# A change to a kernel

A Trainium2 kernel in raw Bass for eight cores. Each change is traced through the code before it is run; then its result is given, and at the end why.

## The inputs

From the reference program:

~~~python
kernel_name = 'mk_prb_d1_jaxref_r4_2d4126'
~~~

The reference program's inputs, by name, type and shape, before any split over the cores:

~~~text
L0_attn_x: float32 [8, 512, 256]
L0_attn_W_q: float32 [256, 256]
L0_attn_b_q: float32 [256]
L0_attn_W_k: float32 [256, 256]
L0_attn_b_k: float32 [256]
L0_attn_W_v: float32 [256, 256]
L0_attn_b_v: float32 [256]
L0_attn_W_o: float32 [256, 256]
L0_attn_b_o: float32 [256]
L0_attn_rel_k_table: float32 [5, 16]
L0_attn_rel_v_table: float32 [5, 16]
L0_ffn_W_r: float32 [256, 256]
L0_ffn_W_k: float32 [256, 256]
L0_ffn_W_v: float32 [256, 256]
L0_ffn_mu_r: float32 [256]
L0_ffn_mu_k: float32 [256]
~~~

## The kernel

This version passes the check below. Parts that the changes do not touch are left out, as marked.

~~~python
from contextlib import ExitStack
import numpy as np
import concourse.bass as bass
from concourse import mybir
F32 = mybir.dt.float32
F16 = mybir.dt.float16
ALU = mybir.AluOpType
AX = mybir.AxisListType
ACT = mybir.ActivationFunctionType
CORES = 8
P = 128
SEQ, E = 512, 256
HEADS, HD = 16, 16
CH = E // P
TB = SEQ // P
GROUP = 4
NG = HEADS // GROUP
PAIRS = HEADS // 2
SCALE = 0.25
M_UNIT = 64.0
TWO_UNITS = float(np.full(2, M_UNIT, np.float16).view(np.float32)[0])
MASKED = -1e30
EPS = 1e-5
M_ROW = 3 * HD
APART = 64
KEY_AT = [768, 0, 512, 384]
HEAD_COLS = 1280
STACK_ROWS = 64
SETS = [(pair, 1) for pair in range(PAIRS)]
SET_OF = list(range(PAIRS))
EARLY_SETS = 2
SHIFT = 112
(B_Q, B_K, B_V, REL_0, REL_1, REL_2, MU_R, MU_K, REL_V0) = range(0, 18, 2)
COLS = 18
WARM_UP = 12
STEPS = 64
LAST = 112
FIRST_FILL = 24
FILLS = [[(0, 0)], [(3, 384), (1, 0)], [(2, 0)]]
FILL_AT = [0, 3, 6]
EXP_AT = [0, 1, 3, 4, 6]
PV_AT = {0: 0, 2: 1, 3: 3, 5: 2}
PV_ORDER = [0, 1, 3, 2]
PE_AT = {
    1: [("proj", 0, 1, 0)], 3: [("proj", 0, 1, 1)], 5: [("proj", 1, 1, 0)], 7: [("proj", 1, 1, 1)],
    9: [("pairs", 0, 0)], 10: [("pairs", 0, 1)], 11: [("pairs", 0, 2)], 12: [("pairs", 0, 3), ("v", 0)],
    13: [("v", 1)], 14: [("v", 2)], 16: [("v", 4)], 17: [("v", 5)], 18: [("v", 6)],
    15: [("v", 3), ("m", 0)], 19: [("v", 7)], 20: [("m", 1)],
    21: [("pairs", 1, 0)], 22: [("pairs", 1, 1)], 23: [("pairs", 1, 2)], 24: [("pairs", 1, 3)],
    26: [("m", 2)], 34: [("m", 3)], 42: [("m", 4)], 52: [("m", 5)], 58: [("m", 6)], 66: [("m", 7), ("gate", 0)],
    27: [("ffn_k", 0, 0)], 28: [("ffn_k", 0, 1)], 32: [("ffn_k", 1, 0)], 33: [("ffn_k", 1, 1)],
    49: [("heads", 0)], 67: [("heads", 1)], 81: [("heads", 2)],
    68: [("gate", 1), ("gate", 2)], 70: [("gate", 3)], 72: [("gate", 4)], 73: [("gate", 5)],
    74: [("gate", 6)], 75: [("gate", 7)],
    76: [("ffn_v", 0)], 78: [("ffn_v", 1)], 79: [("ffn_v", 2)], 80: [("ffn_v", 3)], 82: [("ffn_v", 4)],
    84: [("yT", 0)], 85: [("ffn_v", 5)],
    95: [("ffn_v", 6), ("ffn_v", 7), ("heads", 3)], 96: [("o", 0)], 97: [("yT", 1)], 98: [("o", 1)],
    99: [("o", 2)], 100: [("o", 3)],
}
ACT_AT = {
    4: [("take_k", 1)], 6: [("mask_pair", 2)], 8: [("take_q", 1), ("take_k_near", 1)],
    10: [("band", 0), ("mask_pair", 3)],
    16: [("m_row", 0), ("band_exp", 0), ("v", 0)],
    19: [("v", 1)], 21: [("m_row", 1), ("band_exp", 1)],
    25: [("band", 1)],
    27: [("m_row", 2)], 28: [("band_exp", 2)], 29: [("relu", 0)], 34: [("relu", 1)],
    35: [("m_row", 3)], 36: [("band_exp", 3)],
    43: [("m_row", 4)], 44: [("band_exp", 4)], 47: [("oT", 0)], 53: [("m_row", 5)], 54: [("band_exp", 5)],
    59: [("m_row", 6)], 60: [("band_exp", 6)], 63: [("oT", 1)], 67: [("m_row", 7)], 68: [("band_exp", 7)],
    76: [("tanh", 0)], 77: [("tanh", 1)], 80: [("oT", 2)],
    88: [("yT", 0)], 94: [("oT", 3)], 98: [("yT", 1)],
}
DVE_AT = {
    12: [("beside", 0, 0)], 13: [("beside", 0, 1), ("settle", 0)], 14: [("shift", 0)], 16: [("settle", 1)], 17: [("shift", 1)],
    24: [("settle", 2)], 25: [("shift", 2)], 27: [("beside", 1, 0)], 28: [("beside", 1, 1)],
    32: [("settle", 3)], 33: [("shift", 3)],
    30: [("square", 0)], 35: [("square", 1)],
    40: [("settle", 4)], 41: [("shift", 4)],
    48: [("settle", 5)], 49: [("shift", 5)],
    50: [("denom", 0)], 52: [("invert", 0)], 53: [("normalise", 0)],
    56: [("settle", 6)], 57: [("shift", 6)],
    64: [("settle", 7), ("shift", 7)],
    72: [("denom", 1)], 74: [("invert", 1)], 75: [("normalise", 1)],
    84: [("denom", 2)], 86: [("invert", 2)], 87: [("normalise", 2)], 88: [("ffn", 0)],
    99: [("denom", 3)], 100: [("invert", 3)], 101: [("normalise", 3)], 102: [("yT_end",)], 103: [("ffn", 1)],
    104: [("out", 0)], 105: [("out", 1)],
}
def mixer_block(nc, x, w_qk_in, w_rest_in, cols_in_dram, rows_in_dram, out):
    with ExitStack() as ctx:
        def sb(name, shape, dt=F32):
            return ctx.enter_context(nc.sbuf_tensor(name, shape, dt))
        def sem(name):
            return ctx.enter_context(nc.semaphore(name))
        x_nat = sb("x_nat", [P, TB, E])
        w_qk = sb("w_qk", [P, 2, CH, E])
        w_rest = sb("w_rest", [P, 5, CH, E])
        cols = sb("cols", [P, COLS])
        rows = sb("rows", [P, E + 3 * HD])
        w_v, w_o = w_rest[:, 0], w_rest[:, 4]
        b_o_all = rows[:, 0:E]
# ... lines 101 to 119 left out
        q_pair = sb("q_pair", [P, 4, SEQ], F16)
        q_stack = sb("q_stack", [P, PAIRS, SEQ], F16)
        k_stack = sb("k_stack", [P, PAIRS, SEQ], F16)
        split_q = [nc.dram_tensor(f"split_q{c}", (2 * P, SEQ), F16, kind="Internal").ap() for c in range(CH)]
        split_k = [nc.dram_tensor(f"split_k{c}", (2 * P, SEQ), F16, kind="Internal").ap() for c in range(CH)]
        band = [sb(f"band{c}", [P, TB, 2, 8]) for c in range(CH)]
        beside = [sb(f"beside{c}", [P, TB, 8]) for c in range(CH)]
        mx = [sb(f"mx{s}", [P, 2 * n, TB]) for s, (_, n) in enumerate(SETS)]
        m16 = [sb(f"m16_{s}", [P, 2 * n, TB], F16) for s, (_, n) in enumerate(SETS)]
        mT = [sb(f"mT{s}", [2 * n * TB, P], F16) for s, (_, n) in enumerate(SETS)]
        band_arg = sb("band_arg", [P, 2, HEADS, TB])
        band_exp = sb("band_exp", [P, 2, HEADS, TB])
        band_sum = [sb(f"band_sum{g}", [P, GROUP, TB]) for g in range(NG)]
        band_a, band_b = sb("band_a", [P, TB, GROUP, HD]), sb("band_b", [P, TB, GROUP, HD])
        band_v = [sb(f"band_v{g}", [P, TB, GROUP, HD]) for g in range(NG)]
        v0 = sb("v0", [P, TB, HEADS, 2 * HD])
        v_own, v_next, v_prev = (sb(n, [P, TB, E]) for n in ("v_own", "v_next", "v_prev"))
        oT = [sb(f"oT{g}", [P, SEQ]) for g in range(NG)]
        denom, inv = ([sb(f"{n}{g}", [P, TB, GROUP]) for g in range(NG)] for n in ("denom", "inv"))
        num = [sb(f"num{g}", [P, TB, GROUP, HD]) for g in range(NG)]
        y = xn
        yT = sb("yT", [P, CH, SEQ])
        dx, xr, xk = (sb(n, [P, CH, SEQ]) for n in ("dx", "xr", "xk"))
        ffn_act = sb("ffn_act", [P, CH, SEQ])
        gate = dx[:, :, :].rearrange("p c n -> p (c n)").rearrange("p (t n) -> p t n", n=E)
        w_sum = sb("w_sum", [P, TB, E])
        result = w_sum
        probs = [sb(f"probs{i}", [P, GROUP, HEAD_COLS]) for i in (1, 0)][::-1]
        qf, kf = sb("qf", [P, CH, SEQ]), sb("kf", [P, CH, SEQ])
        k_own, k_prev = sb("k_own", [P, CH, SEQ]), sb("k_prev", [P, CH, SEQ])
        band_prod = sb("band_prod", [P, CH, 2, SEQ])
        def psum(name, *shape):
            return ctx.enter_context(nc.psum_tensor(name, [P, *shape], F32))
        bank = [psum(f"bank{i}", SEQ) for i in range(3)]
        fill_banks = psum("fill_banks", 3, SEQ)
        bank += [fill_banks[:, i, :] for i in range(3)] + [psum(f"bank{i}", SEQ) for i in (6, 7)]
        max_bank, fill_bank, o_bank, turn = bank[0:3], bank[3:6], bank[6], bank[7]
        xn_bank = {(0, 0): bank[6], (1, 0): bank[7], (0, 1): bank[5], (1, 1): bank[1]}
        proj_bank = {(0, 0): bank[4], (1, 0): bank[5], (0, 1): bank[6], (1, 1): bank[7]}
        ffn_k_bank, gate_bank, ffn_v_bank, attn_bank, y_bank = (
            (o_bank, o_bank), (bank[0], bank[1]), (bank[2], bank[0]), (bank[1], bank[2]), (bank[3], turn))
        x_in = [sem(f"x_in{j}") for j in range(2)]
        w_in = [sem(f"w_{n}_in") for n in ("k", "q", "v", "ffn_o")]
        stack_ends, ones_ready = sem("stack_ends"), sem("ones_ready")
        cols_in, rows_in = sem("cols_in"), sem("rows_in")
        warm_ready, ident_ready, consts_ready, cols_ready, rows_ready = (
            sem(n) for n in ("warm_ready", "ident_ready", "consts_ready", "cols_ready", "rows_ready"))
        stats_made, aggr_made, roots_made, rstd_made, xn_made, xn_turned = (
            sem(n) for n in ("stats_made", "aggr_made", "roots_made", "rstd_made", "xn_made", "xn_turned"))
        xf_act, xf_dve = sem("xf_act"), sem("xf_dve")
        proj_made = [sem("k_made"), sem("q_made")]
        kh_made, kf_made, qf_made, qh_made, q_masked, q_masked_act = (
            sem(n) for n in ("kh_made", "kf_made", "qf_made", "qh_made", "q_masked", "q_masked_act"))
        k_near_made = sem("k_near_made")
        low_made, split_stored, stack_loaded = sem("low_made"), [], []
        for c in range(CH):
            split_stored.append([sem(f"stored_{n}{c}") for n in ("kh", "qh", "kl", "ql")])
            stack_loaded.append(sem(f"stack_loaded{c}"))
        prod_made, pairs_summed, band_taken, beside_made = (
            sem(n) for n in ("prod_made", "pairs_summed", "band_taken", "beside_made"))
        max_scored = [sem("first_max_scored"), sem("second_max_scored")]
        max_taken, m_rounded, m_turned, m_copied, band_shifted, band_exped = (
            sem(n) for n in ("max_taken", "m_rounded", "m_turned", "m_copied", "band_shifted",
                             "band_exped"))
        m_row = [sem(f"m_row{s}") for s in range(len(SETS))]
        v_made, v_taken, v_sides_made, v_shifted = (
            sem(n) for n in ("v_made", "v_taken", "v_sides_made", "v_shifted"))
        scored = [sem("first_scored"), sem("second_scored")]
        probs_made, probs_masked, o_added, o_taken = (
            sem(n) for n in ("probs_made", "probs_masked", "o_added", "o_taken"))
        band_step, band_values, heads_turned, heads_taken, denom_made, inv_made, y_made = (
            sem(n) for n in ("band_step", "band_values", "heads_turned", "heads_taken", "denom_made", "inv_made",
                             "y_made"))
        y_turned, yT_stored, yT_end_stored, attn_made, summed = (
            sem(n) for n in ("y_turned", "yT_stored", "yT_end_stored", "attn_made", "summed"))
        dx_made, xk_made, xr_made, ffn_k_made, relu_made, squared, gate_made, tanh_made = (
            sem(n) for n in ("dx_made", "xk_made", "xr_made", "ffn_k_made", "relu_made", "squared", "gate_made",
                             "tanh_made"))
        ffn_v_made, ffn_taken, residual_made, ffn_added = (
            sem(n) for n in ("ffn_v_made", "ffn_taken", "residual_made", "ffn_added"))
        out_stored = sem("out_stored")
        def heads_of(s):
            first, n = SETS[s]
            return 2 * first, 2 * (first + n)
        def in_chunk(s):
            lo, hi = heads_of(s)
            return lo // 8, slice(lo % 8, lo % 8 + hi - lo)
        block = ctx.enter_context(nc.Block())
        @block.sync
        def _(sp):
            x_rows = x.rearrange("(t p) e -> p t e", p=P)
            for j in range(2):
                sp.dma_start(x_nat[:, 2 * j:2 * j + 2, :], x_rows[:, 2 * j:2 * j + 2, :]).then_inc(x_in[j], 16)
            for n in (1, 0):
                sp.dma_start(w_qk[:, n], w_qk_in[:, n]).then_inc(w_in[n], 16)
            sp.dma_start(cols[:, :], cols_in_dram).then_inc(cols_in, 16)
            sp.dma_start(rows[:, :], rows_in_dram).then_inc(rows_in, 16)
            sp.wait_ge(x_in[0], 16)
            sp.wait_ge(x_in[1], 16)
            sp.dma_start(w_rest[:, 0:1], w_rest_in[:, 0:1]).then_inc(w_in[2], 16)
            sp.wait_ge(w_in[0], 16)
            sp.wait_ge(w_in[1], 16)
            sp.dma_start(w_rest[:, 1:5], w_rest_in[:, 1:5]).then_inc(w_in[3], 16)
            def store(c, n, src, dst, half, ready, value):
                sp.wait_ge(ready, value)
                sp.dma_start(dst[c][P * half:P * (half + 1), :], src[:, c, :]).then_inc(split_stored[c][n], 16)
            def load(c, stored, stack, src, slab, first, halves):
                for n in stored:
                    sp.wait_ge(split_stored[c][n], 16)
                rows = src[c].rearrange("(l b e i) t -> b l e (i t)", l=2, b=2, i=4)
                for b in range(2):
                    at = APART * b + HD * slab
                    sp.dma_start(stack[at:at + HD * halves, 4 * c:4 * c + 4, :].rearrange("p i t -> p (i t)"),
                                 rows[b, first:first + halves]).then_inc(stack_loaded[c], 16)
            def stores(c):
                store(c, 0, kh, split_k, 0, kh_made, c + 1)
                store(c, 1, qh, split_q, 0, qh_made, c + 1)
                store(c, 2, kl, split_k, 1, low_made, 2 * c + 1)
                store(c, 3, ql, split_q, 1, low_made, 2 * c + 2)
            def loads(c):
                load(c, (0,), k_stack, split_k, 0, 0, 1)
                load(c, (1,), q_stack, split_q, 2, 0, 1)
                load(c, (0, 2), k_stack, split_k, 1, 0, 2)
                load(c, (1, 3), q_stack, split_q, 0, 0, 2)
            def store_m(s):
                sp.wait_ge(m_copied, s + 1)
                sp.dma_start(q_stack[M_ROW::APART, s, :].rearrange("b (t q) -> b t q", q=P),
                             mT[s][:, :]).then_inc(m_row[s], 16)
            sp.wait_ge(stack_ends, 2)
            stores(0)
            loads(0)
            stores(1)
            loads(1)
            store_m(EARLY_SETS)
            sp.wait_ge(v_sides_made, 2)
            sp.wait_ge(consts_ready, 5)
            sp.dma_start(v_prev[1:SHIFT + 1, :, :], v_next[0:SHIFT, :, :]).then_inc(v_shifted, 16)
            sp.dma_start(v_prev[SHIFT + 1:P, :, :], v_next[SHIFT:P - 1, :, :]).then_inc(v_shifted, 16)
            sp.dma_start(v_prev[0:1, 1:TB, :], v_next[P - 1:P, 0:TB - 1, :]).then_inc(v_shifted, 16)
            for s in range(EARLY_SETS + 1, len(SETS)):
                store_m(s)
            out_rows = out.rearrange("(t p) e -> p t e", p=P)
            for j in range(2):
                sp.wait_ge(summed, j + 1)
                sp.dma_start(out_rows[:, 2 * j:2 * j + 2, :], result[:, 2 * j:2 * j + 2, :]).then_inc(out_stored, 16)
            sp.wait_ge(out_stored, 32)
        @block.gpsimd
        def _(pool):
# ... lines 268 to 300 left out
            def low_halves(c):
                for whole, high, low, made, high_made in ((kf, kh, kl, kf_made, kh_made), (qf, qh, ql, qf_made, qh_made)):
                    pool.wait_ge(made, c + 1)
                    pool.wait_ge(high_made, c + 1)
                    nc.gpsimd.tensor_tensor(low[:, c, :], whole[:, c, :], high[:, c, :], ALU.subtract).then_inc(low_made, 1)
            def band_products(c):
                pool.wait_ge(k_near_made, 2 * c + 2)
                pool.wait_ge(qf_made, c + 1)
                nc.gpsimd.tensor_tensor(band_prod[:, c, 0, :], k_own[:, c, :], qf[:, c, :], ALU.mult)
                nc.gpsimd.tensor_tensor(band_prod[:, c, 1, 1:SEQ], k_prev[:, c, 0:SEQ - 1], qf[:, c, 1:SEQ],
                                        ALU.mult).then_inc(prod_made, 1)
            def value_sides(dst, rel):
                wide = [P, TB * HEADS, HD]
                nc.gpsimd.tensor_tensor(dst[:, :, :].rearrange("p t (h d) -> p (t h) d", d=HD),
                                        v0[:, :, :, 0:HD].rearrange("p t h d -> p (t h) d"),
                                        rel[:, :].unsqueeze(1).to_broadcast(wide), ALU.add).then_inc(v_sides_made, 2)
            def mask(pair, j, fills):
                pool.wait_ge(probs_made, fills)
                width = P if j == TB - 1 else P + 1
                part = probs[pair // 2 % 2][:, 2 * (pair % 2):2 * (pair % 2) + 2, KEY_AT[j]:KEY_AT[j] + width]
                nc.gpsimd.affine_select(out=part, in_=part, compare_op=ALU.is_ge, fill=0.0, base=-2,
                                        pattern=[[0, 2], [1, width]], channel_multiplier=-1).then_inc(probs_masked, 1)
            def mask_pair(pair):
                for j, fills in ((0, 2), (1, 4), (3, 4), (2, 5)):
                    mask(pair, j, 5 * pair + fills)
# ... lines 326 to 345 left out
            def residual(j):
                w = slice(2 * j, 2 * j + 2)
                nc.gpsimd.tensor_tensor(w_sum[:, w, :], x_nat[:, w, :], b_o_all.unsqueeze(1).to_broadcast([P, 2, E]),
                                        ALU.add).then_inc(residual_made, 1)
            def add_ffn(j):
                w = slice(2 * j, 2 * j + 2)
                pool.wait_ge(ffn_taken, j + 1)
                pool.wait_ge(residual_made, j + 1)
                nc.gpsimd.tensor_tensor(w_sum[:, w, :], w_sum[:, w, :], gate[:, w, :], ALU.add).then_inc(ffn_added, 1)
            residual(0)
            residual(1)
# ... lines 357 to 378 left out
        def _(act):
# ... lines 380 to 386 left out
            for j in range(2):
                act.wait_ge(xn_turned, j + 1)
                at = 1 + 2 * P * j
                nc.scalar.activation(xf[:, 0, at:at + 2 * P], xn_bank[0, j][:, 0:2 * P], ACT.Copy).then_inc(xf_act, 1)
            def take_k(c):
                act.wait_ge(proj_made[0], c + 1)
                act.wait_ge(cols_ready, 6)
                for dst, made in ((kh, kh_made), (kf, kf_made)):
                    nc.scalar.activation(dst[:, c, :], proj_bank[0, c][:, :], ACT.Identity,
                                         bias=k_bias[:, c:c + 1]).then_inc(made, 1)
            def take_k_near(c):
                for dst, bias in ((k_own, k_own_bias), (k_prev, k_prev_bias)):
                    nc.scalar.activation(dst[:, c, :], proj_bank[0, c][:, :], ACT.Identity,
                                         bias=bias[:, c:c + 1]).then_inc(k_near_made, 1)
            def take_q(c):
                act.wait_ge(proj_made[1], c + 1)
                act.wait_ge(cols_in, 16)
                for dst, made in ((qh, qh_made), (qf, qf_made)):
                    nc.scalar.activation(dst[:, c, :], proj_bank[1, c][:, :], ACT.Identity,
                                         bias=cols[:, B_Q + c:B_Q + c + 1]).then_inc(made, 1)
            def take_band(c):
                act.wait_ge(pairs_summed, c + 1)
                nc.scalar.activation(band[c][:, :, :, :].rearrange("p t a h -> p (t a h)"), turn[:, 0:2 * 8 * TB],
                                     ACT.Copy).then_inc(band_taken, 1)
            def mask_pair(i):
                nc.scalar.activation(q_pair[:, i, :], qh[:, 0, :], ACT.Copy, scale=pair_ones[:, i:i + 1]).then_inc(q_masked_act, 1)
            def take_v(j):
                act.wait_ge(v_made, j + 1)
                nc.scalar.activation(v0[:, 2 * j:2 * j + 2, :, 0:HD], fill_bank[j][:, :].rearrange("p (t h d) -> p t h d", t=2, d=HD),
                                     ACT.Copy).then_inc(v_taken, 1)
            def take_m(s):
                lo, hi = heads_of(s)
                act.wait_ge(m_turned, s + 1)
                nc.scalar.activation(mT[s][:, :], turn[0:(hi - lo) * TB, 0:P // 2].bitcast(F16), ACT.Copy).then_inc(m_copied, 1)
                if s < EARLY_SETS:
                    act.wait_ge(m_copied, s + 1)
                    nc.scalar.dma_start(q_stack[M_ROW::APART, s, :].rearrange("b (t q) -> b t q", q=P),
                                        mT[s][:, :]).then_inc(m_row[s], 16)
            def exp_band(s):
                lo, hi = heads_of(s)
                act.wait_ge(band_shifted, s + 1)
                nc.scalar.activation(band_exp[:, :, lo:hi, :], band_arg[:, :, lo:hi, :], ACT.Exp,
                                     scale=SCALE).then_inc(band_exped, 1)
            def take_oT(g):
                act.wait_ge(o_added, g + 1)
                nc.scalar.activation(oT[g][:, :], o_bank[:, :], ACT.Copy).then_inc(o_taken, 1)
            def take_yT(c):
                act.wait_ge(y_turned, 2 + c)
                tokens = slice(0, SEQ // (1 + c))
                nc.scalar.activation(yT[:, c, tokens], y_bank[1 - c][:, tokens], ACT.Identity, bias=v_bias[:, c:c + 1]).then_inc(yT_stored, 1)
            def relu(c):
                act.wait_ge(ffn_k_made, c + 1)
                nc.scalar.activation(ffn_act[:, c, :], ffn_k_bank[c][:, :], ACT.Relu, scale=0.5).then_inc(relu_made, 1)
            def tanh(j):
                act.wait_ge(gate_made, j + 1)
                nc.scalar.activation(gate[:, 2 * j:2 * j + 2, :].rearrange("p t n -> p (t n)"), gate_bank[j][:, :],
                                     ACT.Tanh, scale=0.5).then_inc(tanh_made, 1)
            def exp_fill(pair, f):
                g, first = pair // 2, 2 * (pair % 2)
                if f == 0 and pair % 2 == 0 and g >= 2:
                    act.wait_ge(o_added, g - 1)
                if f == 4:
                    act.wait_ge(scored[0], 3 * pair + 3)
                    act.wait_ge(scored[1], 3 * pair + 3)
                    dst = probs[g % 2][:, first:first + 2, KEY_AT[2]:KEY_AT[2] + 2 * P]
                    src = fill_banks[:, 1:3, 0:2 * P]
                else:
                    b, j = f % 2, f // 2
                    act.wait_ge(scored[b], 3 * pair + 1 + j)
                    dst, src = probs[g % 2][:, first + b, KEY_AT[j]:KEY_AT[j] + SEQ], fill_bank[f % 3][:, :]
                nc.scalar.activation(dst, src, ACT.Exp, scale=SCALE).then_inc(probs_made, 1)
            jobs = dict(take_k=take_k, take_k_near=take_k_near, take_q=take_q, band=take_band, mask_pair=mask_pair, v=take_v, m_row=take_m,
                        band_exp=exp_band, oT=take_oT, yT=take_yT, relu=relu, tanh=tanh)
            take_q(0)
            take_k(0)
            take_k_near(0)
            act.wait_ge(ones_ready, 2)
            act.wait_ge(qh_made, 1)
            mask_pair(1)
            for n in range(LAST):
                for job, *args in ACT_AT.get(n, ()):
                    jobs[job](*args)
                pair, at = (n - FIRST_FILL) // 8, (n - FIRST_FILL) % 8
                if 0 <= pair < PAIRS and at in EXP_AT:
                    exp_fill(pair, EXP_AT.index(at))
        @block.vector
        def _(dve):
            dve.wait_ge(ident_ready, 2)
            by_channel = ident[:, :].rearrange("p (b d i) -> p i b d", b=2, i=4)
            nc.vector.tensor_reduce(head_ones[:, :].rearrange("p (i b) -> p i b", b=2), by_channel, AX.X, ALU.add).then_inc(ones_ready, 1)
            nc.vector.tensor_reduce(pair_ones[:, :], by_channel, AX.XY, ALU.add).then_inc(ones_ready, 1)
            for j in range(2):
                dve.wait_ge(x_in[j], 16)
                for t in (2 * j, 2 * j + 1):
                    last = nc.vector.bn_stats(stats[:, t, :], x_nat[:, t, :])
                last.then_inc(stats_made, 1)
                dve.wait_ge(stats_made, j + 1)
                for t in (2 * j, 2 * j + 1):
                    last = nc.vector.bn_aggr(mean_var[:, t, :], stats[:, t, :])
                last.then_inc(aggr_made, 1)
# ... lines 487 to 494 left out
            for j in range(2):
                dve.wait_ge(xn_turned, j + 1)
                at = 1 + 2 * P * j
                nc.vector.tensor_copy(xf[:, 1, at:at + 2 * P], xn_bank[1, j][:, 0:2 * P]).then_inc(xf_dve, 1)
            def mix(c, dst, rest, made):
                dve.wait_ge(dx_made, c + 1)
                nc.vector.scalar_tensor_tensor(dst[:, c, :], dx[:, c, :], rest[:, c:c + 1], xf[:, c, 1:SEQ + 1], ALU.mult,
                                               ALU.add).then_inc(made, 1)
# ... lines 503 to 514 left out
            def near_max(c, step):
                if step == 0:
                    dve.wait_ge(band_taken, c + 1)
                    made = nc.vector.tensor_tensor(beside[c][:, :, :], band[c][:, :, 0, :], band[c][:, :, 1, :], ALU.max)
                else:
                    dve.wait_ge(beside_made, 2 * c + 1)
                    made = nc.vector.tensor_scalar(beside[c][:, :, :], beside[c][:, :, :], -1.0 / M_UNIT, None, ALU.mult)
                made.then_inc(beside_made, 1)
            def settle(s):
                c, eight = in_chunk(s)
                first, n = SETS[s]
                dve.wait_ge(max_taken, 8 * (first + n))
                dve.wait_ge(beside_made, 2 * c + 2)
                nc.vector.scalar_tensor_tensor(m16[s][:, :, :], mx[s][:, :, :], -1.0 / M_UNIT,
                                               beside[c][:, :, eight].rearrange("p t h -> p h t"),
                                               ALU.mult, ALU.min).then_inc(m_rounded, 1)
            def shift_band(s):
                c, eight = in_chunk(s)
                lo, hi = heads_of(s)
                dve.wait_ge(m_rounded, s + 1)
                for a in range(2):
                    last = nc.vector.scalar_tensor_tensor(band_arg[:, a, lo:hi, :], m16[s][:, :, :], M_UNIT,
                                                          band[c][:, :, a, eight].rearrange("p t h -> p h t"),
                                                          ALU.mult, ALU.add)
                last.then_inc(band_shifted, 1)
            def take_heads(g):
                src = turn[:, :].rearrange("p (t h d) -> p t h d", t=TB, h=GROUP)
                dve.wait_ge(heads_turned, g + 1)
                dve.wait_ge(band_values, g + 1)
                nc.vector.tensor_tensor(denom[g][:, :, :], src[:, :, :, HD], band_sum[g][:, :, :].rearrange("p h t -> p t h"),
                                        ALU.add).then_inc(denom_made, 1)
                nc.vector.tensor_tensor(num[g][:, :, :, :], src[:, :, :, 0:HD], band_v[g][:, :, :, :],
                                        ALU.add).then_inc(heads_taken, 1)
            def invert(g):
                dve.wait_ge(denom_made, g + 1)
                nc.vector.reciprocal(inv[g][:, :, :], denom[g][:, :, :]).then_inc(inv_made, 1)
            def normalise(g):
                dve.wait_ge(inv_made, g + 1)
                dve.wait_ge(heads_taken, g + 1)
                nc.vector.tensor_tensor(y[:, :, GROUP * g * HD:GROUP * (g + 1) * HD].rearrange("p t (h d) -> p t h d", d=HD),
                                        num[g][:, :, :, :], inv[g][:, :, :].unsqueeze(3).to_broadcast([P, TB, GROUP, HD]),
                                        ALU.mult).then_inc(y_made, 1)
            def take_yT_end():
                dve.wait_ge(y_turned, 4)
                tokens = slice(SEQ // 2, SEQ)
                nc.vector.tensor_scalar(yT[:, 1, tokens], turn[:, tokens], v_bias[:, 1:2], None, ALU.add).then_inc(yT_end_stored, 1)
            def square(c):
                dve.wait_ge(relu_made, c + 1)
                nc.vector.scalar_tensor_tensor(ffn_act[:, c, :], ffn_k_bank[c][:, :], 0.0, ffn_act[:, c, :], ALU.max,
                                               ALU.mult).then_inc(squared, 1)
            def take_ffn(j):
                dve.wait_ge(ffn_v_made, j + 1)
                dve.wait_ge(tanh_made, j + 1)
                half = gate[:, 2 * j:2 * j + 2, :].rearrange("p t n -> p (t n)")
                nc.vector.scalar_tensor_tensor(half, half, 1.0, ffn_v_bank[j][:, :], ALU.add, ALU.mult).then_inc(ffn_taken, 1)
            def take_out(j):
                dve.wait_ge(attn_made, j + 1)
                dve.wait_ge(ffn_added, j + 1)
                w = slice(2 * j, 2 * j + 2)
                nc.vector.tensor_tensor(result[:, w, :].rearrange("p t n -> p (t n)"), attn_bank[j][:, :],
                                        w_sum[:, w, :].rearrange("p t n -> p (t n)"), ALU.add).then_inc(summed, 1)
            jobs = dict(beside=near_max, settle=settle, shift=shift_band, denom=take_heads, invert=invert,
                        normalise=normalise, yT_end=take_yT_end, square=square, ffn=take_ffn, out=take_out)
            for n in range(LAST):
                if n < STEPS:
# ... lines 580 to 583 left out
                    nc.vector.tensor_tensor_reduce(out=max_bank[n % 3][:, 0:width], in0=max_bank[n % 3][:, 0:width],
                                                   in1=key_mask[:, SEQ - width:SEQ], scale=1.0, scalar=MASKED,
                                                   op0=ALU.add, op1=ALU.max,
                                                   accum_out=mx[s][:, 2 * (pair - SETS[s][0]) + b, qb:qb + 1]).then_inc(max_taken, 1)
                for job, *args in DVE_AT.get(n, ()):
                    jobs[job](*args)
        @block.tensor
        def _(pe):
# ... lines 592 to 603 left out
            pe.wait_ge(xf_dve, 2)
            def project(n, c, ci):
                if ci == 0 and c == 0:
                    pe.wait_ge(w_in[n], 16)
                last = nc.tensor.matmul(proj_bank[n, c][:, :], w_qk[:, n, ci, P * c:P * (c + 1)], xf[:, ci, 1:SEQ + 1],
                                        start=(ci == 0), stop=(ci == CH - 1))
                if ci == CH - 1:
                    last.then_inc(proj_made[n], 1)
            def values(i):
                t, ci = i // CH, i % CH
                if i == 0:
                    pe.wait_ge(w_in[2], 16)
                    pe.wait_ge(k_near_made, 2)
                    pe.wait_ge(qf_made, 1)
                last = nc.tensor.matmul(fill_bank[t // 2][:, E * (t % 2):E * (t % 2 + 1)], xf[:, ci, 1 + P * t:1 + P * (t + 1)],
                                        w_v[:, ci, :], start=(ci == 0), stop=(ci == CH - 1))
                if i % 4 == 3:
                    last.then_inc(v_made, 1)
            def sum_pairs(c, t):
                if t == 0:
                    pe.wait_ge(prod_made, c + 1)
                    pe.wait_ge(consts_ready, 3)
                    pe.wait_ge(ones_ready, 2)
                    pe.wait_ge(*TURN_FREE["pairs", c])
                for a in range(2):
                    at = 8 * (2 * t + a)
                    last = nc.tensor.matmul(turn[:, at:at + 8], band_prod[:, c, a, P * t:P * (t + 1)], head_ones[:, 0:8],
                                            start=True, stop=True)
                if t == TB - 1:
                    last.then_inc(pairs_summed, 1)
            TURN_FREE = {
                ("m", 0): (band_taken, 1), ("m", 1): (m_copied, 1), ("m", 2): (band_taken, 2), ("m", 3): (m_copied, 3),
                ("m", 4): (m_copied, 4), ("m", 5): (heads_taken, 1), ("m", 6): (m_copied, 6), ("m", 7): (m_copied, 7),
                ("pairs", 0): (qf_made, 2), ("pairs", 1): (m_copied, 2), ("heads", 0): (m_copied, 5), ("heads", 1): (m_copied, 8),
                ("heads", 2): (heads_taken, 2), ("y", 0): (heads_taken, 3), ("heads", 3): (yT_stored, 1), ("y", 1): (heads_taken, 4),
            }
            def turn_m(s):
                n = SETS[s][1]
                pe.wait_ge(m_rounded, s + 1)
                pe.wait_ge(*TURN_FREE["m", s])
                if s == 0:
                    pe.wait_ge(ident_ready, 3)
                nc.tensor.transpose(turn[0:2 * n * TB, 0:P // 2].bitcast(F16), m16[s][:, :, :].rearrange("p h t -> p (h t)"),
                                    ident16[:, :]).then_inc(m_turned, 1)
            def turn_heads(g):
                pe.wait_ge(o_taken, g + 1)
                pe.wait_ge(*TURN_FREE["heads", g])
                for t in range(TB):
                    last = nc.tensor.transpose(turn[:, P * t:P * (t + 1)], oT[g][:, P * t:P * (t + 1)], ident[:, :])
                last.then_inc(heads_turned, 1)
            def turn_y(c):
                pe.wait_ge(y_made, 2 * c + 2)
                for j in range(2):
                    if c == 1 and j == 0:
                        pe.wait_ge(probs_made, 5 * PAIRS - 1)
                    else:
                        pe.wait_ge(*TURN_FREE["y", c])
                    for t in (2 * j, 2 * j + 1):
                        last = nc.tensor.transpose((y_bank[0] if c == 1 and j == 0 else turn)[:, P * t:P * (t + 1)],
                                                   y[:, t, P * c:P * (c + 1)], ident[:, :])
                    last.then_inc(y_turned, 1)
            def ffn_keys(c, ci):
                if ci == 0:
                    pe.wait_ge(*((k_near_made, 4) if c == 0 else (squared, 1)))
                    pe.wait_ge(xk_made, CH)
                    pe.wait_ge(w_in[3], 16)
                last = nc.tensor.matmul(ffn_k_bank[c][:, :], w_rest[:, 1, ci, P * c:P * (c + 1)], xk[:, ci, :],
                                        start=(ci == 0), stop=(ci == CH - 1))
                if ci == CH - 1:
                    last.then_inc(ffn_k_made, 1)
            def gates(i):
                t, ci = i // CH, i % CH
                if i == 0:
                    pe.wait_ge(xr_made, CH)
                    pe.wait_ge(max_taken, STEPS)
                last = nc.tensor.matmul(gate_bank[t // 2][:, E * (t % 2):E * (t % 2 + 1)],
                                        xr[:, ci, P * t:P * (t + 1)], w_rest[:, 2, ci, :], start=(ci == 0), stop=(ci == CH - 1))
                if i % 4 == 3:
                    last.then_inc(gate_made, 1)
            def ffn_values(i):
                t, ci = i // CH, i % CH
                if i == 0:
                    pe.wait_ge(squared, 2)
                if i == 4:
                    pe.wait_ge(tanh_made, 1)
                last = nc.tensor.matmul(ffn_v_bank[t // 2][:, E * (t % 2):E * (t % 2 + 1)],
                                        ffn_act[:, ci, P * t:P * (t + 1)], w_rest[:, 3, ci, :], start=(ci == 0), stop=(ci == CH - 1))
                if i % 4 == 3:
                    last.then_inc(ffn_v_made, 1)
            def project_out(i):
                ci, j = i // 2, i % 2
                if ci == 0:
                    pe.wait_ge(*((tanh_made, 2) if j == 0 else (ffn_taken, 1)))
                if j == 0:
                    pe.wait_ge(yT_stored, ci + 1)
                elif ci == 1:
                    pe.wait_ge(yT_end_stored, 1)
                for t in (2 * j, 2 * j + 1):
                    last = nc.tensor.matmul(attn_bank[j][:, E * (t % 2):E * (t % 2 + 1)], yT[:, ci, P * t:P * (t + 1)],
                                            w_o[:, ci, :], start=(ci == 0 and t % 2 == 0), stop=(ci == CH - 1),
                                            skip_group_check=True)
                if ci == CH - 1:
                    last.then_inc(attn_made, 1)
            def max_scores(n):
                pair, qb = n // 8, TB - 1 - n % 8 // 2
                qs, ks = slice(P * qb, P * (qb + 1)), slice(0, P * (qb + 1))
                if n == 0:
                    pe.wait_ge(kh_made, 1)
                if n == STEPS // 2:
                    pe.wait_ge(stack_loaded[1], 16 * 8)
                if n < STEPS // 2 and n % 8 == 0:
                    pe.wait_ge(*((q_masked, 1) if pair == 0 else (q_masked_act, pair)))
                for b in range(2):
                    if n + b >= 3:
                        pe.wait_ge(max_taken, n + b - 2)
                    if pair < 4:
                        rows = slice(APART * b, APART * (b + 1))
                        query, keys = q_pair[rows, pair, qs], kh[rows, 0, ks]
                    else:
                        rows = slice(APART * b, APART * b + M_ROW)
                        query, keys = q_stack[rows, pair, qs], k_stack[rows, pair, ks]
                    nc.tensor.matmul(max_bank[(n + b) % 3][:, ks], query, keys, start=True, stop=True).then_inc(max_scored[b], 1)
            def fill(pair, f):
                if f == 0:
                    pe.wait_ge(stack_loaded[pair // 4], 16 * 8)
                    pe.wait_ge(m_row[pair], 16)
                    if pair == 0:
                        pe.wait_ge(v_taken, 2)
                if pair > 0 or f > 0:
                    pe.wait_ge(probs_made, 5 * pair + f if f == 0 else 5 * pair + f + 1)
                for j, col in FILLS[f]:
                    for b in range(2):
                        rows = slice(APART * b, APART * b + STACK_ROWS)
                        last = nc.tensor.matmul(fill_bank[(2 * f + b) % 3][:, col:col + SEQ - P * j],
                                                k_stack[rows, pair, P * j:P * (j + 1)], q_stack[rows, pair, P * j:SEQ],
                                                start=True, stop=True)
                        if (j, col) == FILLS[f][-1]:
                            last.then_inc(scored[b], 1)
            def weigh_values(g, j):
                pe.wait_ge(probs_masked, 8 * g + 5 + PV_ORDER.index(j))
                if j == PV_ORDER[0]:
                    if g == 0:
                        pe.wait_ge(squared, 2)
                        pe.wait_ge(consts_ready, 4)
                    else:
                        pe.wait_ge(o_taken, g)
                for i in range(GROUP):
                    last = nc.tensor.matmul(o_bank[32 * i:32 * (i + 1), P * j:SEQ], v0[:, j, GROUP * g + i, :],
                                            probs[g % 2][:, i, KEY_AT[j]:KEY_AT[j] + SEQ - P * j], start=(j == PV_ORDER[0]),
                                            stop=(j == PV_ORDER[-1]), skip_group_check=True)
                if j == PV_ORDER[-1]:
                    last.then_inc(o_added, 1)
            jobs = dict(proj=project, v=values, pairs=sum_pairs, m=turn_m, heads=turn_heads, yT=turn_y,
                        ffn_k=ffn_keys, gate=gates, ffn_v=ffn_values, o=project_out)
            for n, c, ci in ((1, 0, 0), (1, 0, 1), (0, 0, 0), (0, 0, 1)):
                project(n, c, ci)
            for n in range(LAST):
                if n < STEPS and n % 2 == 0:
                    max_scores(n)
                pair, at = (n - FIRST_FILL) // 8, (n - FIRST_FILL) % 8
                if 0 <= pair < PAIRS and at in FILL_AT:
                    fill(pair, FILL_AT.index(at))
                g, at = (n - FIRST_FILL) // 16 - 1, (n - FIRST_FILL) % 16
                if 0 <= g < NG and at in PV_AT:
                    weigh_values(g, PV_AT[at])
                for job, *args in PE_AT.get(n, ()):
                    jobs[job](*args)
def kernel(L0_attn_x, L0_attn_W_q, L0_attn_b_q, L0_attn_W_k, L0_attn_b_k, L0_attn_W_v, L0_attn_b_v, L0_attn_W_o,
           L0_attn_b_o, L0_attn_rel_k_table, L0_attn_rel_v_table, L0_ffn_W_r, L0_ffn_W_k, L0_ffn_W_v, L0_ffn_mu_r,
           L0_ffn_mu_k):
    import concourse.bacc as bacc
    from concourse.bass_utils import run_bass_kernel_spmd
    def by_channel(w):
        return np.asarray(w).reshape(CH, P, E).transpose(1, 0, 2)
    def column(v):
        return np.asarray(v).reshape(CH, P).T
    apart = np.arange(E).reshape(CH, PAIRS // CH, 2, HD).transpose(0, 2, 3, 1).reshape(-1)
    w_qk = np.stack([by_channel(np.asarray(L0_attn_W_k)[:, apart]), by_channel(np.asarray(L0_attn_W_q)[:, apart])], axis=1)
    w_rest = np.stack([by_channel(L0_attn_W_v), by_channel(np.asarray(L0_ffn_W_k).T), by_channel(np.asarray(L0_ffn_W_r).T),
                       by_channel(np.asarray(L0_ffn_W_v).T), by_channel(L0_attn_W_o)], axis=1)
    rel_k = [np.tile(np.asarray(L0_attn_rel_k_table)[r], HEADS)[apart] for r in range(3)]
    cols = np.concatenate([column(v) for v in (np.asarray(L0_attn_b_q)[apart], np.asarray(L0_attn_b_k)[apart], L0_attn_b_v, *rel_k, L0_ffn_mu_r, L0_ffn_mu_k,
                                              np.tile(np.asarray(L0_attn_rel_v_table)[0], HEADS))], axis=1)
    row = np.concatenate([np.asarray(L0_attn_b_o), np.asarray(L0_attn_rel_v_table)[0:3].reshape(-1)])
    rows = np.broadcast_to(row, (P, row.size))
    shared = {n: np.ascontiguousarray(a) for n, a in (("w_qk_dram", w_qk), ("w_rest_dram", w_rest), ("cols_dram", cols), ("rows_dram", rows))}
    x = np.asarray(L0_attn_x)
    nc = bacc.Bacc("TRN2", target_bir_lowering=False, num_devices=CORES, dynamic_dma_scratch_size=4096)
    args = [nc.dram_tensor("x_dram", (SEQ, E), F32, kind="ExternalInput").ap()]
    args += [nc.dram_tensor(n, a.shape, F32, kind="ExternalInput").ap() for n, a in shared.items()]
    args.append(nc.dram_tensor("out_dram", (SEQ, E), F32, kind="ExternalOutput").ap())
    mixer_block(nc, *args)
    run = run_bass_kernel_spmd(nc, [{"x_dram": np.ascontiguousarray(x[b]), **shared} for b in range(CORES)],
                               core_ids=list(range(CORES)))
    return np.stack([run.results[b]["out_dram"] for b in range(CORES)])
~~~

## The check

Each version is built for the chip and then run in the instruction-level simulator with its race detector on. The run must end, and the outputs must be finite and agree with the reference within bounds. A version can fail by a data race, a semaphore race, a deadlock, NaN or inf, wrong values, a read of memory that it has not written, or a refusal by the build. The simulator fills memory that was never written with NaN and refuses most reads of bytes that still belong to an earlier tile. The race detector takes semaphore waits and drains, with what follows from them, as order. Queue order serves between TensorE's matmuls and transposes, except in the row-tile case below; on another engine it does not order a compute instruction's write after an earlier compute instruction's read, whatever the distance. It also counts as data races, when nothing orders them, two engines on one PSUM bank and 32-partition quadrant, reads included; two matmuls from different row tiles of one tiling mode into one bank and quadrant; and two Pool instructions in which different Q7 cores both read or both write the same 16 partitions, the cores being counted from each operand's start partition. A wait on an engine's compute instruction covers its earlier compute instructions. Most reads of SBUF or PSUM bytes last written under another tensor's name are refused, padding included.

## Change 1, to the kernel above

~~~diff
--- before.py
+++ after.py
@@ -35,54 +35,51 @@
 WARM_UP = 12
 STEPS = 64
 LAST = 112
-FIRST_FILL = 24
+FILL_FIRST = [24, 31, 38, 45, 52, 58, 64, 70]
+PV_FIRST = [45, 57, 70, 78]
 FILLS = [[(0, 0)], [(3, 384), (1, 0)], [(2, 0)]]
 FILL_AT = [0, 3, 6]
 EXP_AT = [0, 1, 3, 4, 6]
-PV_AT = {0: 0, 2: 1, 3: 3, 5: 2}
+PV_AT = [0, 2, 3, 5]
 PV_ORDER = [0, 1, 3, 2]
 PE_AT = {
     1: [("proj", 0, 1, 0)], 3: [("proj", 0, 1, 1)], 5: [("proj", 1, 1, 0)], 7: [("proj", 1, 1, 1)],
     9: [("pairs", 0, 0)], 10: [("pairs", 0, 1)], 11: [("pairs", 0, 2)], 12: [("pairs", 0, 3), ("v", 0)],
-    13: [("v", 1)], 14: [("v", 2)], 16: [("v", 4)], 17: [("v", 5)], 18: [("v", 6)],
-    15: [("v", 3), ("m", 0)], 19: [("v", 7)], 20: [("m", 1)],
-    21: [("pairs", 1, 0)], 22: [("pairs", 1, 1)], 23: [("pairs", 1, 2)], 24: [("pairs", 1, 3)],
-    26: [("m", 2)], 34: [("m", 3)], 42: [("m", 4)], 52: [("m", 5)], 58: [("m", 6)], 66: [("m", 7), ("gate", 0)],
-    27: [("ffn_k", 0, 0)], 28: [("ffn_k", 0, 1)], 32: [("ffn_k", 1, 0)], 33: [("ffn_k", 1, 1)],
-    49: [("heads", 0)], 67: [("heads", 1)], 81: [("heads", 2)],
-    68: [("gate", 1), ("gate", 2)], 70: [("gate", 3)], 72: [("gate", 4)], 73: [("gate", 5)],
-    74: [("gate", 6)], 75: [("gate", 7)],
-    76: [("ffn_v", 0)], 78: [("ffn_v", 1)], 79: [("ffn_v", 2)], 80: [("ffn_v", 3)], 82: [("ffn_v", 4)],
-    84: [("yT", 0)], 85: [("ffn_v", 5)],
-    95: [("ffn_v", 6), ("ffn_v", 7), ("heads", 3)], 96: [("o", 0)], 97: [("yT", 1)], 98: [("o", 1)],
-    99: [("o", 2)], 100: [("o", 3)],
+    13: [("v", 1)], 14: [("v", 2)], 15: [("v", 3), ("m", 0)], 16: [("v", 4)], 17: [("v", 5)], 18: [("v", 6)], 19: [("v", 7)],
+    20: [("m", 1), ("ffn_k", 0, 0)], 21: [("pairs", 1, 0)], 22: [("pairs", 1, 1)], 23: [("pairs", 1, 2)], 24: [("ffn_k", 0, 1)],
+    25: [("pairs", 1, 3)], 27: [("m", 2)], 28: [("ffn_k", 1, 0)], 29: [("ffn_k", 1, 1)],
+    32: [("gate", 0)], 33: [("gate", 1)], 34: [("gate", 2)], 35: [("gate", 3), ("m", 3)],
+    36: [("ffn_v", 0)], 37: [("ffn_v", 1)], 39: [("ffn_v", 2)], 40: [("gate", 4), ("ffn_v", 3)],
+    41: [("gate", 5)], 42: [("gate", 6)], 43: [("gate", 7), ("m", 4)],
+    52: [("heads", 0)], 54: [("m", 5), ("ffn_v", 4)], 55: [("ffn_v", 5)], 56: [("ffn_v", 6), ("ffn_v", 7)],
+    59: [("m", 6)], 64: [("heads", 1)], 67: [("m", 7)], 72: [("yT", 0)], 79: [("heads", 2)], 77: [("o", 0)], 78: [("o", 1)],
+    86: [("heads", 3)], 97: [("yT", 1)], 98: [("o", 2)], 99: [("o", 3)],
 }
 ACT_AT = {
     4: [("take_k", 1)], 6: [("mask_pair", 2)], 8: [("take_q", 1), ("take_k_near", 1)],
     10: [("band", 0), ("mask_pair", 3)],
     16: [("m_row", 0), ("band_exp", 0), ("v", 0)],
     19: [("v", 1)], 21: [("m_row", 1), ("band_exp", 1)],
-    25: [("band", 1)],
-    27: [("m_row", 2)], 28: [("band_exp", 2)], 29: [("relu", 0)], 34: [("relu", 1)],
-    35: [("m_row", 3)], 36: [("band_exp", 3)],
-    43: [("m_row", 4)], 44: [("band_exp", 4)], 47: [("oT", 0)], 53: [("m_row", 5)], 54: [("band_exp", 5)],
-    59: [("m_row", 6)], 60: [("band_exp", 6)], 63: [("oT", 1)], 67: [("m_row", 7)], 68: [("band_exp", 7)],
-    76: [("tanh", 0)], 77: [("tanh", 1)], 80: [("oT", 2)],
-    88: [("yT", 0)], 94: [("oT", 3)], 98: [("yT", 1)],
+    25: [("band", 1)], 26: [("relu", 0)],
+    27: [("m_row", 2)], 28: [("band_exp", 2)], 30: [("relu", 1)],
+    35: [("tanh", 0), ("m_row", 3)], 36: [("band_exp", 3)],
+    43: [("tanh", 1), ("m_row", 4)], 44: [("band_exp", 4)], 51: [("oT", 0)], 55: [("m_row", 5)], 56: [("band_exp", 5)],
+    59: [("m_row", 6)], 60: [("band_exp", 6)], 63: [("oT", 1)], 68: [("m_row", 7)], 69: [("band_exp", 7)],
+    73: [("yT", 0)], 76: [("oT", 2)],
+    85: [("oT", 3)], 98: [("yT", 1)],
 }
 DVE_AT = {
     12: [("beside", 0, 0)], 13: [("beside", 0, 1), ("settle", 0)], 14: [("shift", 0)], 16: [("settle", 1)], 17: [("shift", 1)],
-    24: [("settle", 2)], 25: [("shift", 2)], 27: [("beside", 1, 0)], 28: [("beside", 1, 1)],
-    32: [("settle", 3)], 33: [("shift", 3)],
-    30: [("square", 0)], 35: [("square", 1)],
-    40: [("settle", 4)], 41: [("shift", 4)],
+    24: [("settle", 2)], 25: [("shift", 2)], 27: [("beside", 1, 0), ("square", 0)], 28: [("beside", 1, 1)],
+    31: [("square", 1)], 32: [("settle", 3)], 33: [("shift", 3)],
+    40: [("settle", 4)], 41: [("shift", 4), ("ffn", 0)],
     48: [("settle", 5)], 49: [("shift", 5)],
-    50: [("denom", 0)], 52: [("invert", 0)], 53: [("normalise", 0)],
-    56: [("settle", 6)], 57: [("shift", 6)],
+    53: [("denom", 0)], 54: [("invert", 0)], 55: [("normalise", 0)],
+    56: [("settle", 6)], 57: [("shift", 6), ("ffn", 1)],
     64: [("settle", 7), ("shift", 7)],
-    72: [("denom", 1)], 74: [("invert", 1)], 75: [("normalise", 1)],
-    84: [("denom", 2)], 86: [("invert", 2)], 87: [("normalise", 2)], 88: [("ffn", 0)],
-    99: [("denom", 3)], 100: [("invert", 3)], 101: [("normalise", 3)], 102: [("yT_end",)], 103: [("ffn", 1)],
+    66: [("denom", 1)], 67: [("invert", 1)], 68: [("normalise", 1)],
+    84: [("denom", 2)], 86: [("invert", 2)], 87: [("normalise", 2)],
+    99: [("denom", 3)], 100: [("invert", 3)], 101: [("normalise", 3)], 102: [("yT_end",)],
     104: [("out", 0)], 105: [("out", 1)],
 }
 def mixer_block(nc, x, w_qk_in, w_rest_in, cols_in_dram, rows_in_dram, out):
@@ -157,7 +154,7 @@
         xn_bank = {(0, 0): bank[6], (1, 0): bank[7], (0, 1): bank[5], (1, 1): bank[1]}
         proj_bank = {(0, 0): bank[4], (1, 0): bank[5], (0, 1): bank[6], (1, 1): bank[7]}
         ffn_k_bank, gate_bank, ffn_v_bank, attn_bank, y_bank = (
-            (o_bank, o_bank), (bank[0], bank[1]), (bank[2], bank[0]), (bank[1], bank[2]), (bank[3], turn))
+            (o_bank, o_bank), (o_bank, o_bank), (turn, turn), (bank[1], bank[2]), (bank[3], turn))
         x_in = [sem(f"x_in{j}") for j in range(2)]
         w_in = [sem(f"w_{n}_in") for n in ("k", "q", "v", "ffn_o")]
         stack_ends, ones_ready = sem("stack_ends"), sem("ones_ready")
@@ -466,9 +463,9 @@
             for n in range(LAST):
                 for job, *args in ACT_AT.get(n, ()):
                     jobs[job](*args)
-                pair, at = (n - FIRST_FILL) // 8, (n - FIRST_FILL) % 8
-                if 0 <= pair < PAIRS and at in EXP_AT:
-                    exp_fill(pair, EXP_AT.index(at))
+                for pair in range(PAIRS):
+                    if n - FILL_FIRST[pair] in EXP_AT:
+                        exp_fill(pair, EXP_AT.index(n - FILL_FIRST[pair]))
         @block.vector
         def _(dve):
             dve.wait_ge(ident_ready, 2)
@@ -632,10 +629,11 @@
                 if t == TB - 1:
                     last.then_inc(pairs_summed, 1)
             TURN_FREE = {
-                ("m", 0): (band_taken, 1), ("m", 1): (m_copied, 1), ("m", 2): (band_taken, 2), ("m", 3): (m_copied, 3),
-                ("m", 4): (m_copied, 4), ("m", 5): (heads_taken, 1), ("m", 6): (m_copied, 6), ("m", 7): (m_copied, 7),
-                ("pairs", 0): (qf_made, 2), ("pairs", 1): (m_copied, 2), ("heads", 0): (m_copied, 5), ("heads", 1): (m_copied, 8),
-                ("heads", 2): (heads_taken, 2), ("y", 0): (heads_taken, 3), ("heads", 3): (yT_stored, 1), ("y", 1): (heads_taken, 4),
+                ("pairs", 0): (qf_made, 2), ("m", 0): (band_taken, 1), ("m", 1): (m_copied, 1), ("pairs", 1): (m_copied, 2),
+                ("m", 2): (band_taken, 2), ("m", 3): (m_copied, 3), ("ffn_v", 0): (m_copied, 4), ("m", 4): (ffn_taken, 1),
+                ("heads", 0): (m_copied, 5), ("m", 5): (heads_taken, 1), ("ffn_v", 1): (m_copied, 6), ("m", 6): (ffn_taken, 2),
+                ("heads", 1): (m_copied, 7), ("m", 7): (heads_taken, 2), ("y", 0): (m_copied, 8), ("heads", 2): (yT_stored, 1),
+                ("heads", 3): (heads_taken, 3), ("y", 1): (heads_taken, 4),
             }
             def turn_m(s):
                 n = SETS[s][1]
@@ -675,7 +673,9 @@
                 t, ci = i // CH, i % CH
                 if i == 0:
                     pe.wait_ge(xr_made, CH)
-                    pe.wait_ge(max_taken, STEPS)
+                    pe.wait_ge(squared, 2)
+                if i == 4:
+                    pe.wait_ge(tanh_made, 1)
                 last = nc.tensor.matmul(gate_bank[t // 2][:, E * (t % 2):E * (t % 2 + 1)],
                                         xr[:, ci, P * t:P * (t + 1)], w_rest[:, 2, ci, :], start=(ci == 0), stop=(ci == CH - 1))
                 if i % 4 == 3:
@@ -684,16 +684,16 @@
                 t, ci = i // CH, i % CH
                 if i == 0:
                     pe.wait_ge(squared, 2)
-                if i == 4:
-                    pe.wait_ge(tanh_made, 1)
+                if i % 4 == 0:
+                    pe.wait_ge(*TURN_FREE["ffn_v", i // 4])
                 last = nc.tensor.matmul(ffn_v_bank[t // 2][:, E * (t % 2):E * (t % 2 + 1)],
                                         ffn_act[:, ci, P * t:P * (t + 1)], w_rest[:, 3, ci, :], start=(ci == 0), stop=(ci == CH - 1))
                 if i % 4 == 3:
                     last.then_inc(ffn_v_made, 1)
             def project_out(i):
                 ci, j = i // 2, i % 2
-                if ci == 0:
-                    pe.wait_ge(*((tanh_made, 2) if j == 0 else (ffn_taken, 1)))
+                if ci == 0 and j == 0:
+                    pe.wait_ge(max_taken, STEPS)
                 if j == 0:
                     pe.wait_ge(yT_stored, ci + 1)
                 elif ci == 1:
@@ -743,7 +743,7 @@
                 pe.wait_ge(probs_masked, 8 * g + 5 + PV_ORDER.index(j))
                 if j == PV_ORDER[0]:
                     if g == 0:
-                        pe.wait_ge(squared, 2)
+                        pe.wait_ge(tanh_made, 2)
                         pe.wait_ge(consts_ready, 4)
                     else:
                         pe.wait_ge(o_taken, g)
@@ -760,12 +760,12 @@
             for n in range(LAST):
                 if n < STEPS and n % 2 == 0:
                     max_scores(n)
-                pair, at = (n - FIRST_FILL) // 8, (n - FIRST_FILL) % 8
-                if 0 <= pair < PAIRS and at in FILL_AT:
-                    fill(pair, FILL_AT.index(at))
-                g, at = (n - FIRST_FILL) // 16 - 1, (n - FIRST_FILL) % 16
-                if 0 <= g < NG and at in PV_AT:
-                    weigh_values(g, PV_AT[at])
+                for pair in range(PAIRS):
+                    if n - FILL_FIRST[pair] in FILL_AT:
+                        fill(pair, FILL_AT.index(n - FILL_FIRST[pair]))
+                for g in range(NG):
+                    if n - PV_FIRST[g] in PV_AT:
+                        weigh_values(g, PV_ORDER[PV_AT.index(n - PV_FIRST[g])])
                 for job, *args in PE_AT.get(n, ()):
                     jobs[job](*args)
 def kernel(L0_attn_x, L0_attn_W_q, L0_attn_b_q, L0_attn_W_k, L0_attn_b_k, L0_attn_W_v, L0_attn_b_v, L0_attn_W_o,
~~~

### Trace

1. The diff, hunk by hunk.
 - Tables: fills start per pair at `FILL_FIRST`, value products at `PV_FIRST`; `PE_AT`, `ACT_AT`, `DVE_AT` are re-timed.
 - Banks: `gate_bank` becomes (`o_bank`, `o_bank`), i.e. bank 6; `ffn_v_bank` becomes (`turn`, `turn`), i.e. bank 7.
 - The ACT and PE loops scan all pairs and groups.
 - `TURN_FREE` is rewritten, with two `ffn_v` entries.
 - `gates` waits `squared` 2 and, at i=4, `tanh_made` 1.
 - `ffn_values` waits on `TURN_FREE["ffn_v", ...]`.
 - `project_out` waits `max_taken` 64 instead of `tanh_made`/`ffn_taken`.
 - `weigh_values` g=0 waits `tanh_made` 2.

2. Loop tables. Old `PV_AT` gave j = 0, 1, 3, 2 at offsets 0, 2, 3, 5; the new lookup in `PV_ORDER` gives the same. Pairs 4 and 5 meet at step 58 (52+6 and 58), pairs 5 and 6 at 64, pairs 6 and 7 at 70. Both engines scan pairs upward, so the older pair's f=2 fill or f=4 exp goes first. All names needed by the printed loops exist.

3. Bank 6 chain. `proj_bank[0,1]` is bank 6, read by ACT through `take_k_near(1)`. `ffn_keys(0,0)` at 20 waits `k_near_made` 4. `relu(0)` and `square(0)` read it; `ffn_keys(1,0)` at 28 waits `squared` 1, which itself follows `relu_made` 1. `gates(0)` waits `squared` 2. `gates(4)` at 40 waits `tanh_made` 1, so ACT's read of the first half is over before the bank is rewritten. `weigh_values(0, 0)` waits `tanh_made` 2. Later groups wait `o_taken`. No two engines meet here.

4. Accumulation flags in shared banks. Is an open group cleared by another `start`? The Trainium skill's PSUM page says a first matmul clears written-bits over the bank and its quadrants, not the data. Gates run t=0 (i=0,1), then t=1 (i=2,3), so each group is finished before the next starts. `ffn_v` 0,1 then 2,3 is the same on bank 7, with no other write to bank 7 between steps 36 and 40. Nothing is lost.

5. Bank 7 (`turn`) in PE order: pairs0 9–12, m0 15, m1 20, pairs1 21–25, m2 27, m3 35, ffn_v0 36–40, m4 43, heads0 52, m5 then ffn_v1 54–56, m6 59, heads1 64, m7 67, y0 72, heads2 79, heads3 86, y1 97. The waits name the preceding reader each time: ffn_v0 `m_copied` 4, m4 `ffn_taken` 1, heads0 `m_copied` 5, m5 `heads_taken` 1, ffn_v1 `m_copied` 6, m6 `ffn_taken` 2, heads1 `m_copied` 7, m7 `heads_taken` 2, y0 `m_copied` 8, heads2 `yT_stored` 1. `take_heads` reads twice, but the sum carrying `heads_taken` is the later instruction. The chain has no gap.

6. Deadlock, steps 20–45. PE 28 needs `square(0)` at DVE 27, behind `beside(1,0)`, which needs `band(1)` at ACT 25, from pairs at PE 25. `relu(0)` at ACT 26 needs PE 24. PE 32 needs `square(1)` at DVE 31, from `relu(1)` at ACT 30, from PE 29. ACT 35 takes `tanh(0)` and `m_row(3)`, both from PE 35; PE 36 waits `m_copied` 4 from that. PE 37, fill(1,2), wants `probs_made` 8, given at ACT 34. `ffn(0)` at DVE 41 needs PE 40; PE 42 wants `max_taken` 40 and 41, and the reductions through n=41 precede `ffn(0)`. PE 43 then gets `ffn_taken` 1. ACT 43 needs PE 43 only. No cycle.

7. Deadlock, steps 45–64. o_added 1 comes at PE 50, `oT(0)` at ACT 51, heads0 at PE 52, `denom(0)` at DVE 53, m5 at PE 54. `ffn_v` 4, also at PE 54, waits `m_copied` 6 from ACT 55; ACT needs before it only exps 0 and 1 of pair 4, scored by the fill at PE 52. PE 58: fill(4,2) wants 23, then fill(5,0) wants 25, supplied by the f=4 exp at ACT 58 from the fill just issued; `m_row[5]` follows ACT 55 through SP. `ffn(1)` at DVE 57 needs PE 56; m6 at PE 59 needs DVE 57. PE 64 gets `o_taken` 2 from ACT 63, after PE 62.

8. Could `band_values` 2 arrive too late for m7 at PE 67? This wait is earlier than before (it used to serve heads2 at 81). The Pool call order and `near_values` are left out. The old code needed `band_values` 1 at PE 52, before pair 3 was fully scored (fill at 54), so near work is interleaved early with the masks. Trouble requires `band_values` 2 to stand after pair 6's last mask, which needs PE 70. The printed lines show no such order; this remains the one unseen dependence. The other inputs are early: `band_exp` 3 is at ACT 36.

9. Steps 67–112. m7, then `m_row(7)` at ACT 68, frees fill(7,0) at 70 and y0 at 72, whose `y_made` 2 is DVE 68. PV g2 at 70 uses masks 21–24, from pair 5, exped by ACT 64. PV g3 at 78 uses pair 7, exped by ACT 76. `oT(2)` at ACT 76 follows PE 75, `oT(3)` at 85 follows PE 83. heads3, `normalise(3)`, y1 and the last `o` jobs are in order.

10. Probability buffers and row tiles. Pair 4 overwrites `probs[0]` after `o_added` 1, pair 6 `probs[1]` after `o_added` 2. At 58, fill(4,2) b=0 writes bank 4 from row 0 and fill(5,0) b=1 writes it from row 64. The wait on `probs_made` 25 stands between them, and ACT's f=4 exp has waited both `scored` counts, so the two row tiles cannot overlap.

11. Attention banks. `o` 0 at 77 writes bank 1, `o` 1 at 78 bank 2. Gates and `ffn_v` no longer use these, and `max_taken` 64 covers their last reductions. `yT_stored` 1 is waited at i=0, and i=1 follows on PE. The odd t omits `start`, so it relies on bits cleared by the even t; no other write enters banks 1 and 2 before i=2 and 3. Sums are complete.

12. `gate` is the memory of `dx`. `tanh(0)` moves to ACT 35: have both mixes read `dx`? `mix` increments `xk_made` and `xr_made`; PE waits `xk_made` 2 in `ffn_keys` and `xr_made` 2 in `gates`, and `tanh` waits `gate_made`. Reads are finished. `add_ffn` still waits `ffn_taken` before reading `gate`. `ffn_act`'s readers wait `squared` 2.

13. No fault was found. The riskiest new access is `ffn_v` in the `turn` bank at step 54, closed by `("ffn_v", 1): (m_copied, 6)` before and `("m", 6): (ffn_taken, 2)` after. The residual doubt is the unseen Pool order of step 8. The forecast is a pass.

Verdict before the run: it passes the check (chance of passing: 85 in 100).

### Result

The version passed the check.

## Why change 1 passed

A near version deadlocked:

~~~text
DeadlockException: Deadlock detected!
simulate(): machine quiescent with 17 timeline(s) still parked — deadlock:
  core 0 I-1007: parked on SemWait { wait: SyncWait { sync_type: semaphore, id: 192, ant_name: Some("tanh_made"), wait_mode: sem_ge_imm, wait_value: Some(2), wait_reg: None }, receive_overhead_ns: 12 }
  core 0 I-119: parked on SemWait { wait: SyncWait { sync_type: semaphore, id: 152, ant_name: Some("m_copied"), wait_mode: sem_ge_imm, wait_value: Some(5), wait_reg: None }, receive_overhead_ns: 0 }
[cut]
~~~

From that version to this one:

~~~diff
--- before.py
+++ after.py
@@ -37,5 +37,5 @@
 LAST = 112
 FILL_FIRST = [24, 31, 38, 45, 52, 58, 64, 70]
-PV_FIRST = [40, 54, 66, 78]
+PV_FIRST = [45, 57, 70, 78]
 FILLS = [[(0, 0)], [(3, 384), (1, 0)], [(2, 0)]]
 FILL_AT = [0, 3, 6]
@@ -52,6 +52,6 @@
     36: [("ffn_v", 0)], 37: [("ffn_v", 1)], 39: [("ffn_v", 2)], 40: [("gate", 4), ("ffn_v", 3)],
     41: [("gate", 5)], 42: [("gate", 6)], 43: [("gate", 7), ("m", 4)],
-    51: [("m", 5)], 52: [("ffn_v", 4)], 53: [("ffn_v", 5)], 54: [("ffn_v", 6)], 55: [("ffn_v", 7)], 48: [("heads", 0)],
-    59: [("m", 6)], 60: [("heads", 1)], 66: [("m", 7)], 72: [("yT", 0)], 76: [("heads", 2)], 77: [("o", 0)], 79: [("o", 1)],
+    52: [("heads", 0)], 54: [("m", 5), ("ffn_v", 4)], 55: [("ffn_v", 5)], 56: [("ffn_v", 6), ("ffn_v", 7)],
+    59: [("m", 6)], 64: [("heads", 1)], 67: [("m", 7)], 72: [("yT", 0)], 79: [("heads", 2)], 77: [("o", 0)], 78: [("o", 1)],
     86: [("heads", 3)], 97: [("yT", 1)], 98: [("o", 2)], 99: [("o", 3)],
 }
@@ -64,7 +64,7 @@
     27: [("m_row", 2)], 28: [("band_exp", 2)], 30: [("relu", 1)],
     35: [("tanh", 0), ("m_row", 3)], 36: [("band_exp", 3)],
-    43: [("tanh", 1), ("m_row", 4)], 44: [("band_exp", 4)], 47: [("oT", 0)], 51: [("m_row", 5)], 54: [("band_exp", 5)],
-    59: [("m_row", 6)], 60: [("band_exp", 6)], 61: [("oT", 1)], 67: [("m_row", 7)], 68: [("band_exp", 7)],
-    73: [("yT", 0)], 74: [("oT", 2)],
+    43: [("tanh", 1), ("m_row", 4)], 44: [("band_exp", 4)], 51: [("oT", 0)], 55: [("m_row", 5)], 56: [("band_exp", 5)],
+    59: [("m_row", 6)], 60: [("band_exp", 6)], 63: [("oT", 1)], 68: [("m_row", 7)], 69: [("band_exp", 7)],
+    73: [("yT", 0)], 76: [("oT", 2)],
     85: [("oT", 3)], 98: [("yT", 1)],
 }
@@ -75,6 +75,6 @@
     40: [("settle", 4)], 41: [("shift", 4), ("ffn", 0)],
     48: [("settle", 5)], 49: [("shift", 5)],
-    50: [("denom", 0)], 52: [("invert", 0)], 53: [("normalise", 0)],
-    56: [("settle", 6), ("ffn", 1)], 57: [("shift", 6)],
+    53: [("denom", 0)], 54: [("invert", 0)], 55: [("normalise", 0)],
+    56: [("settle", 6)], 57: [("shift", 6), ("ffn", 1)],
     64: [("settle", 7), ("shift", 7)],
     66: [("denom", 1)], 67: [("invert", 1)], 68: [("normalise", 1)],
~~~

The change puts `gate_bank` on `o_bank`, so group 0's first value product must wait for the second tanh: `pe.wait_ge(tanh_made, 2)`. That count needs `gate_made` 2, raised only by `gates(7)`, which stands on the same PE queue at step 43: `43: [("gate", 7), ("m", 4)]`. A PE wait placed ahead of it can never end.

`PV_FIRST = [45, 57, 70, 78]` keeps the order. `gates(7)` is issued at 43, `tanh(1)` runs at ACT 43, and the wait comes at 45, needing nothing later on PE.

The near version had `PV_FIRST = [40, 54, 66, 78]`. At step 40 the loop calls `weigh_values` before that step's `PE_AT` jobs, so PE parks before `gates(4)` to `gates(7)`. The message shows a wait for `tanh_made` 2. `take_ffn(1)` on DVE also waits for that count, but only after `ffn_v_made` 2, which a PE parked at step 40 never raises, so the wait shown is the one in `weigh_values`. The wait for `m_copied` 5 is likely SP's `store_m(4)`: `m` 4 also stands at PE step 43, behind the parked wait.

The rule comes from the code: a wait on an in-order queue must not depend on a later instruction of that queue. The Trainium skill says matmuls start and complete in program order. The near order was not run on a chip.

The trace in hindsight. The forecast was right. Step 6 comes nearest, with PE 43 and ACT 43 in order, but neither it nor step 7 tests the wait for `tanh_made` 2 at PE 45; step 3 treats that wait only as bank protection.

Step 7, "only exps 0 and 1 of pair 4": false. Pair 3's f=4 exp at ACT 51, after `oT(0)`, also comes first; its fill is at PE 51, so nothing breaks.

Step 8, "Trouble requires band_values 2 to stand after pair 6's last mask": false. The masks at j=1 and j=3 need `probs_made` 34, from ACT 68 after `m_row(7)`, so they already depend on m7. Step 8 rested on the left-out Pool order; the result settles that the checked run ends.

To carry over. When a re-timing moves a queue's wait, check that the increment it needs, followed through the other engines, does not start at an instruction later on the same queue, including the order of calls within one step.
